# A change to a kernel

A Trainium2 kernel in raw Bass. Each change is traced through the code before it is run; then its result is given, and at the end why.

## The inputs

The reference program's inputs, by name, type and shape:

~~~text
x: float32 [64, 256, 256]
ctx_1024: float32 [64, 77, 256]
g_xattn: float32 [1]
g_ffn: float32 [1]
L0_xattn_Wq: float32 [256, 256]
L0_xattn_Wkv: float32 [256, 512]
L0_xattn_Wfc: float32 [256, 256]
L0_xattn_fc_b: float32 [256]
L0_xattn_qn_w: float32 [64]
L0_xattn_kn_w: float32 [64]
L0_ffn_Wr: float32 [8, 256]
L0_ffn_We: float32 [8, 256, 256]
~~~

## The kernel

This version passes the check below. Parts that the changes do not touch are left out, as marked.

~~~python
from contextlib import ExitStack
import concourse.bass as bass
from concourse import mybir
F32 = mybir.dt.float32
F32R = mybir.dt.float32r
BF16 = mybir.dt.bfloat16
ALU = mybir.AluOpType
ACT = mybir.ActivationFunctionType
AX = mybir.AxisListType
P = 128
B, LQ, D = 64, 256, 256
LK = 77
H, DH = 4, 64
# ... lines 14 to 16 left out
KC = D // P
BP = 2
PAIRS = B // BP
SUB = LQ // P
T = BP * SUB
TOK = T * P
HK = H * LK
PC = -(-HK // P)
CTX_ROWS = B * LK
# ... lines 26 to 34 left out
def v_pieces():
    for h in range(H):
        row = h * LK
        while row < (h + 1) * LK:
            c = row // P
            end = min((h + 1) * LK, (c + 1) * P)
            yield V_BLOCKS.index((c, h // 2)), row - c * P, row - h * LK, end - row, h
# ... lines 42 to 48 left out
    def __init__(self, sem, per_pair, unit=1):
        self.sem, self.per_pair, self.unit = sem, per_pair, unit
    def at(self, pair, k=None):
        return (pair.n * self.per_pair + (self.per_pair if k is None else k)) * self.unit
    def before(self, pair, back=1):
# ... lines 54 to 57 left out
def build(nc, x, ctx_in, g_xattn, g_ffn, Wq, Wkv, Wfc, fc_b, qn_w, kn_w, Wr, We, out):
    es = ExitStack()
    with es:
# ... lines 61 to 66 left out
        def sig(name, per_pair, unit=1):
            return Signal(sem(name), per_pair, unit)
        x_v = x.rearrange("(n b) (q s) d -> n q b (s d)", b=BP, s=SUB)
        out_v = out.rearrange("(n b) (q s) d -> n q b (s d)", b=BP, s=SUB)
# ... lines 71 to 73 left out
        kT_of = kT_d.rearrange("p m (n b k) -> n p b m k", b=BP, k=LK)
        v_of = v_d.rearrange("(n b k) a d -> n k a b d", b=BP, k=LK)
        ident = sb("ident", [P, P])
        before = sb("before", [P, P], BF16)
# ... lines 78 to 110 left out
        kd = sb("kd", [P, BP, KC, 2, LK])
        v_nat = sb("v_nat", [P, V_HELD, 2, D], F32R)
        vf = sb("vf", [P, 2 * BP, len(V_BLOCKS), P], F32R)
        qT = sb("qT", [P, KC, TOK])
        q_sq = sb("q_sq", [P, SUB, SUB * D])
        q_ss = sb("q_ss", [P, T * H])
        q_ve = sb("q_ve", [P, T * H])
        q_r = sb("q_r", [P, T, H])
        s_max = sb("s_max", [P, T, H])
        s_bias = sb("s_bias", [P, T, H])
# ... lines 121 to 123 left out
        pT = sb("pT", [P, 2, BP, PC, SUB, P], F32R)
        oT = sb("oT", [P, 2, KC, TOK], F32R)
        x1 = sb("x1", [P, 2, T, D])
        stats2 = sb("stats2", [P, T, 6])
        mv2 = sb("mv2", [P, T, 2])
        ve2 = sb("ve2", [P, T])
        rstd2 = sb("rstd2", [P, T])
        shift2 = sb("shift2", [P, T])
        xn2 = sb("xn2", [P, T, D])
        x2T = sb("x2T", [P, 2, 2, KC, TOK], F32R)
        lgT = sb("lgT", [2 * E, TOK])
        lg = sb("lg", [P, T, E])
        lg_lo = sb("lg_lo", [P, T, E])
        lg2 = sb("lg2", [P, T, E])
        eq = sb("eq", [P, T, E])
        rank = sb("rank", [P, T, E])
        first = sb("first", [P, T])
        top = sb("top", [P, 2, T])
        mask = sb("mask", [P, 2, T, E])
        both = sb("both", [P, T, E], BF16)
        gap = sb("gap", [P, T])
        egap = sb("egap", [P, T])
        den = sb("den", [P, T])
        w_top = sb("w_top", [P, 2, T])
        g_part = sb("g_part", [P, 2, T, E])
        g_all = sb("g_all", [P, T, E])
        gate = sb("gate", [P, 2, T, E])
        acc_v = ctx_sb[:, 0:T]
        a_out = sb("a_out", [P, 2, E // 2, D])
        a_sum = sb("a_sum", [P, 2, D])
        y = ctx_sb[:, T:2 * T]
        bkA, bkB, bkC, bkD, bkE, bkF = (bank(f"bk{c}") for c in "ABCDEF")
        bkM = [bank("bkM0"), bank("bkM1")]
        lgT_ps = bkC[0:2 * E, :]
        lg_ps = bkC[:, 0:T * 2 * E].rearrange("p (t a e) -> p t a e", a=2, e=E)
        pos_ps = bkC[:, T * 2 * E:T * 3 * E]
        front_banks = [bkA, bkB]
        front_banks_in_fill = [bkM[0], bkM[1]]
        kv_banks_in_fill = [bkD, bkE, bkM[0], bkM[1]]
        s_bank = [bkA, bkB, bkD, bkE]
        o_bank = [bkF, bkC]
        fc_bank = [bkA, bkB]
        x2T_bank = [bkF, bkC]
        ROUTE_HALF, GAP_STEP, ROUTE_STEPS = 7, 9, 14
        w_in = sem("w_in")
        stage_in = [sem(f"stage_in{n}") for n in range(6)]
        stage_used = sem("stage_used")
        const_ready = sem("const_ready")
        tanh_ready = sem("tanh_ready")
        hi_ready = sem("hi_ready")
        setup_v = sem("setup_v")
        waits_alone = sem("waits_alone")
        x_in = [sem("x_in0"), sem("x_in1")]
        ctx_in_sem = [sem("ctx_in0"), sem("ctx_in1")]
        ctx_late_in = [sem("ctx_late_in0"), sem("ctx_late_in1")]
        y_out = [sig("y_out0", 1, 16), sig("y_out1", 1, 16)]
        stats1_done = sig("stats1_done", 4)
        var1_done = sig("var1_done", 5)
        rstd1_done = sig("rstd1_done", 1)
        shift1_done = sig("shift1_done", 1)
        xn1_done = sig("xn1_done", T)
        xb_done = sig("xb_done", T)
        xT_ps = sig("xT_ps", KC)
        xT_hi = sig("xT_hi", KC)
        xT_lo = sig("xT_lo", KC)
        cT_ps, cT_hi, cT_lo = sem("cT_ps"), sem("cT_hi"), sem("cT_lo")
        kv_ps = sem("kv_ps")
        k_sq_done, k_ss_done, k_ve_done, k_r_done = sem("k_sq_done"), sem("k_ss_done"), sem("k_ve_done"), sem("k_r_done")
        kn_done = sem("kn_done")
        v_hi, v_lo = sem("v_hi"), sem("v_lo")
        kT_ps, kT_copied = sem("kT_ps"), sem("kT_copied")
        v_stored = [sem(f"v_stored{i}") for i in range(V_HELD)]
        kT_stored = [sem(f"kT_stored{i}") for i in range(K_HELD)]
        V_PIECES = list(v_pieces())
        v_put = sig("v_put", 2 * len(V_PIECES), 16)
        kd_in = sig("kd_in", 2 * KC, 16)
        q_ps = sig("q_ps", SUB)
        q_sq_done = sig("q_sq_done", SUB)
        q_nat_done = sig("q_nat_done", SUB)
        q_ss_done = sig("q_ss_done", SUB)
        qT_ps = sig("qT_ps", SUB)
        qT_done = sig("qT_done", SUB)
# ... lines 206 to 213 stand in the diff
        pT_ps = sig("pT_ps", T)
        pT_hi = sig("pT_hi", T)
        pT_lo = sig("pT_lo", T)
        o_ps = sig("o_ps", BP)
        o_hi = sig("o_hi", BP)
        o_lo = sig("o_lo", BP)
        fc_ps = sig("fc_ps", 2)
        x1_done = sig("x1_done", 2)
        stats2_done = sig("stats2_done", T)
        var2_done = sig("var2_done", T + 1)
        rstd2_done = sig("rstd2_done", 1)
        shift2_done = sig("shift2_done", 1)
        xn2_done = sig("xn2_done", T)
        x2T_ps = sig("x2T_ps", KC)
        x2T_hi = sig("x2T_hi", KC)
        x2T_lo = sig("x2T_lo", KC)
        lgT_ready = sig("lgT_ready", 1)
        lgT_copied = sig("lgT_copied", 1)
        lg_done = sig("lg_done", 1)
        lg_lo_done = sig("lg_lo_done", 1)
        top2 = sig("top2", ROUTE_STEPS)
        egap_done = sig("egap_done", 1)
        GATE_STEPS = 8
        gate_chain = sig("gate_chain", GATE_STEPS)
        pos_done = sig("pos_done", 1)
        CH = T * E // 2
        moe_ps = sig("moe_ps", CH)
        v_added = sig("v_added", CH)
        a_ready = sig("a_ready", CH // 2)
        a_summed = sig("a_summed", 3 * T)
        y_done = [sig(f"y_done{t}", 1) for t in range(T)]
        def chunked(a, n):
# ... lines 246 to 254 left out
              tanh_g[:, 1:2], we[:, :, k].rearrange("p a (e f) -> p a e f", f=D)) for k in range(KC)]
        FRONT_WEIGHTS = 4
        UNGATED = 2
        STAGE0_USERS = 3
        SLOTS = T * E // 2
        def block_rows(c):
            return min(P, CTX_ROWS - c * P)
        def stored(c, held):
            return 16 * (c // held + 1)
        def in_fill(c):
            return c < FILL_BLOCKS
        def cT_psum(c):
            bank = ((bkF, bkC)[c % 2] if in_fill(c) else bkE)
            return bank[:, 0:KC * P].rearrange("p (k r) -> p k r", k=KC)
        def kT_psum(c):
            bank = kv_bank(c) if in_fill(c) else bkE
            return bank[:, 0:KC * P].rearrange("p (m r) -> p m r", m=KC)
        def kv_bank_of(c):
            if not in_fill(c):
                return 0
            return 2 + c % 2 if c >= TWO_BANKS else c % 4
        def kv_bank(c):
            return kv_banks_in_fill[kv_bank_of(c)]
        def kv_bank_user_before(c):
            same = [b for b in range(c) if kv_bank_of(b) == kv_bank_of(c)]
            return same[-1] if same else None
        def ctx_rows_of(c):
            return ctx_sb[:, c % CTX_HELD] if in_fill(c) else ctx_late[:, c % 2]
        def block_of(f):
            c = FILL_BLOCKS - 1 + f.n
            return c if 1 <= f.n and c < BLOCKS else None
        def last_block(f):
            return ((f.n + 1) * BP * LK - 1) // P
# ... lines 288 to 293 stand in the diff
            return o_bank[b][:].rearrange("p (m q) -> p m q", m=KC)
        def front_bank(f, i):
            return (front_banks_in_fill if f.n == 1 else front_banks)[i]
        def qT_half(f, i):
            return front_bank(f, i)[:].rearrange("p (m c) -> p m c", m=KC)
        def product(out, pairs):
            terms = [(l[a], r[b]) for l, r in pairs for a, b in SPLIT_TERMS]
            for i, (l, r) in enumerate(terms):
                mm = nc.tensor.matmul(out, l, r, start=(i == 0), stop=(i == len(terms) - 1))
            return mm
        ZEROS, BIAS_G, SETUP_V = 3, 4, 5
        def tile_before_last(m, t):
            other = y_done[(t + 2) % T]
            return other.before(m) if t < 2 else other.at(m)
        LEAD = 2
        def chunk_of(k, m, p):
            c = k + LEAD
            return (m, c) if c < SLOTS else (p, c - SLOTS)
        def pipeline(engine, fill, step):
            def pair(n):
                return Pair(0, n) if n < PAIRS else None
            fill()
            for n in range(PAIRS):
                step(pair(n), pair(n + 1), pair(n + 2), pair(n + 3))
        block = es.enter_context(nc.Block())
        @block.sync
        def _(sp):
            def load(pair):
                for used in (xb_done, xn1_done):
                    sp.wait_ge(used.sem, used.before(pair, 2))
                    sp.sem_inc(waits_alone, 1)
                sp.dma_start(x_sb[:, pair.parity].rearrange("p (b s) d -> p b (s d)", b=BP),
                             x_v[pair.n]).then_inc(x_in[pair.parity], 16)
# ... lines 327 to 355 left out
            with nc.allow_non_contiguous_dma("small one-time loads"):
                for dst, src in ((tanh_g[:, 0:1], g_xattn.partition_broadcast(P)),
                                 (tanh_g[:, 1:2], g_ffn.partition_broadcast(P)),
                                 (bias_bc[:], fc_b.partition_broadcast(P)),
                                 (qk_w[0:DH, 0:1], qn_w.rearrange("(d o) -> d o", o=1)),
                                 (qk_w[DH:P, 0:1], qn_w.rearrange("(d o) -> d o", o=1)),
                                 (qk_w[0:DH, 1:2], kn_w.rearrange("(d o) -> d o", o=1)),
                                 (qk_w[DH:P, 1:2], kn_w.rearrange("(d o) -> d o", o=1))):
# ... lines 364 to 386 left out
            def put_k(f):
                stored_until(last_block(f))
                sp.wait_ge(s_ps.sem, s_ps.before(f))
                sp.sem_inc(waits_alone, 1)
                for j in range(2):
                    h = slice(j * DH, (j + 1) * DH)
                    for m in range(KC):
                        sp.dma_start(kd[h, :, m, j], kT_of[f.n][h, :, m]).then_inc(kd_in.sem, 16)
            def put_v(f):
                sp.wait_ge(o_ps.sem, o_ps.before(f))
                sp.sem_inc(waits_alone, 1)
                for block, row, k, n, h in V_PIECES:
                    for a in range(2):
                        sp.dma_start(vf[row:row + n, a * BP:(a + 1) * BP, block, (h % 2) * DH:(h % 2 + 1) * DH].bitcast(F32),
                                     v_of[f.n][k:k + n, a, :, h * DH:(h + 1) * DH]).then_inc(v_put.sem, 16)
            def store(pair, b):
                for t in range(b * SUB, (b + 1) * SUB):
                    sp.wait_ge(y_done[t].sem, y_done[t].at(pair))
                    sp.sem_inc(waits_alone, 1)
                sp.dma_start(out_v[pair.n][:, b], y[:, b * SUB:(b + 1) * SUB].rearrange("p s d -> p (s d)")
# ... lines 407 to 443 left out
            for b in range(BP):
                sp.wait_ge(y_out[b].sem, 16 * PAIRS)
        @block.gpsimd
        def _(pool):
# ... lines 448 to 475 left out
            def k_rsqrt(c):
                rows, at = block_rows(c), c % 2
                pool.wait_ge(k_ss_done, c + 1)
                nc.gpsimd.tensor_scalar(k_ve[0:rows, at], k_ss[0:rows, at], 1.0 / DH, EPS, ALU.mult, ALU.add
# ... lines 480 to 484 left out
            def q_rsqrt(f, i):
                pool.wait_ge(q_ve_done.sem, q_ve_done.at(f, i + 1))
                half = slice(i * SUB * H, (i + 1) * SUB * H)
                pow_m_half(q_r[:].rearrange("p t h -> p (t h)")[:, half], q_ve[:, half], SUB * H, P
                           ).then_inc(q_r_done.sem, 1)
            def normalise(f, t):
                pool.wait_ge(p_inv_done.sem, p_inv_done.at(f, t + 1))
                pr = probs[:, t, 0:HK].rearrange("p (h k) -> p h k", k=LK)
                nc.gpsimd.tensor_tensor(pr, pr, p_inv[:, t].unsqueeze(2).to_broadcast([P, H, LK]), ALU.mult
                                        ).then_inc(probs_done.sem, 1)
            def finish_tile(m, t):
# ... lines 496 to 507 left out
                pool.wait_ge(y_out[t // SUB].sem, y_out[t // SUB].before(m))
# ... lines 509 to 569 left out
        def _(act):
# ... lines 571 to 617 left out
                rows = block_rows(c)
                act.wait_ge(kT_ps, c + 1)
                if c >= K_HELD:
                    act.wait_ge(kT_stored[c % K_HELD], stored(c - K_HELD, K_HELD))
                copy(kT_sb[:, c % K_HELD, :, 0:rows],
                     kT_psum(c)[:, :, 0:rows],
                     scale=qk_w[:, 2:3]).then_inc(kT_copied, 1)
            def contexts(blocks):
                for i in blocks:
                    if i + 1 < FILL_BLOCKS:
                        ctx_hi(i + 1)
                    if i == 2:
                        act.wait_ge(setup_v, SETUP_V)
                    if i >= 2:
                        kT_part(i - 2)
                    if i < FILL_BLOCKS:
                        kv(i)
                    if i in HI_AT:
                        weights_hi([HI_AT[i]])
            def xT_part(f, k):
                act.wait_ge(xT_ps.sem, xT_ps.at(f, k + 1))
                act.wait_ge(q_ps.sem, q_ps.before(f))
                copy(xT[:, 0, k], front_bank(f, k)[:]).then_inc(xT_hi.sem, 1)
            def q(f, i):
                act.wait_ge(q_ps.sem, q_ps.at(f, i + 1))
                act.wait_ge(q_ss_done.sem, q_ss_done.before(f))
                nc.scalar.activation(q_sq[:, i], front_bank(f, i)[:], ACT.Square).then_inc(q_sq_done.sem, 1)
                act.wait_ge(xT_ps.sem, xT_ps.at(f))
                copy(q_nat[:, 2 * i:2 * i + 2], front_bank(f, i)[:].rearrange("p (t d) -> p t d", d=D)
                     ).then_inc(q_nat_done.sem, 1)
            def q_part(f, i):
                act.wait_ge(qT_ps.sem, qT_ps.at(f, i + 1))
# ... lines 650 to 661 stand in the diff
            def pT_part(f, t):
                act.wait_ge(pT_ps.sem, pT_ps.at(f, t + 1))
                act.wait_ge(o_ps.sem, o_ps.before(f))
                copy(pT[:, 0, t // SUB, :, t % SUB], p_chunks(t)).then_inc(pT_hi.sem, 1)
            def o_part(f, b):
                act.wait_ge(o_ps.sem, o_ps.at(f, b + 1))
                act.wait_ge(fc_ps.sem, fc_ps.before(f))
                copy(oT[:, 0, :, b * LQ:(b + 1) * LQ], o_half(b)).then_inc(o_hi.sem, 1)
            def x2T_part(p, k):
                act.wait_ge(x2T_ps.sem, x2T_ps.at(p, k + 1))
                act.wait_ge(moe_ps.sem, moe_ps.before(p, 2))
                act.wait_ge(lg_done.sem, lg_done.before(p, 2))
                copy(x2T[:, p.parity, 0, k], x2T_bank[k][:]).then_inc(x2T_hi.sem, 1)
            def logits(p):
                act.wait_ge(lgT_ready.sem, lgT_ready.at(p))
                act.wait_ge(lg_done.sem, lg_done.before(p))
                copy(lgT[:], lgT_ps).then_inc(lgT_copied.sem, 1)
            def router_exp(p):
                act.wait_ge(top2.sem, top2.at(p, GAP_STEP))
                act.wait_ge(gate_chain.sem, gate_chain.before(p))
                nc.scalar.activation(egap[:], gap[:], ACT.Exp).then_inc(egap_done.sem, 1)
            def experts(m, c):
                t = c // (E // 2)
                act.wait_ge(moe_ps.sem, moe_ps.at(m, c + 1))
                act.wait_ge(gate_chain.sem, gate_chain.at(m))
                act.wait_ge(y_done[(t + 2) % T].sem, tile_before_last(m, t))
                for i in range(2):
                    e = 2 * (c % (E // 2)) + i
                    ins = nc.scalar.activation(a_out[:, t % 2, (e // 4) * 2 + i],
                                               bkM[1][:, i * D:(i + 1) * D], ACT.Copy,
                                               scale=gate[:, m.parity, t, e:e + 1])
                ins.then_inc(a_ready.sem, 1)
# ... lines 694 to 824 left out
        def _(dve):
            dve.memset(kd[:].rearrange("p b c d e -> p (b c d e)"), 0.0).then_inc(setup_v, 1)
            dve.memset(vf[:].bitcast(F32).rearrange("p a b c -> p (a b c)"), 0.0).then_inc(setup_v, 1)
            dve.memset(probs[:, :, HK:PC * P], 0.0).then_inc(setup_v, 1)
            def gated_constants():
# ... lines 830 to 832 left out
                nc.vector.scalar_tensor_tensor(out=qk_w[:, 2:3], in0=qk_w[:, 0:1], scalar=float(DH) ** -0.5,
# ... lines 834 to 846 left out
            def expert_lo(k, ep):
                dve.wait_ge(hi_ready, FRONT_WEIGHTS + k + 1)
                pair = slice(ep * 2 * D, (ep + 1) * 2 * D)
# ... lines 850 to 877 left out
            def residual(p, i):
# ... lines 879 to 883 left out
                ts = slice(2 * i, 2 * i + 2)
                nc.vector.tensor_tensor(x1[:, p.parity, ts], fc_bank[i][:].rearrange("p (t d) -> p t d", d=D),
                                        xb[:, ts], ALU.add).then_inc(x1_done.sem, 1)
# ... lines 887 to 895 left out
            def kv(c):
# ... lines 897 to 900 left out
                nc.vector.tensor_reduce(k_ss[0:rows, c % 2], k_sq[0:rows, c % 3].rearrange("k (h d) -> k h d", d=DH),
                                        AX.X, ALU.add).then_inc(k_ss_done, 1)
                dve.wait_ge(v_hi, c + 1)
                v = v_nat[0:rows, c % V_HELD]
                lo(v[:, 1], kv_bank(c)[0:rows, D:2 * D], v[:, 0]).then_inc(v_lo, 1)
            def k_scale(c):
                rows = block_rows(c)
                dve.wait_ge(k_r_done, c + 1)
                nc.vector.tensor_tensor(
                    kn[0:rows, c % 3].rearrange("k (h d) -> k h d", d=DH),
                    kv_bank(c)[0:rows, 0:D].rearrange("k (h d) -> k h d", d=DH),
                    k_r[0:rows, c % 2].unsqueeze(2).to_broadcast([rows, H, DH]), ALU.mult).then_inc(kn_done, 1)
            def contexts(blocks):
                for i in blocks:
                    if i + 1 < FILL_BLOCKS:
                        ctx_lo(i + 1)
                    if 1 <= i < FILL_BLOCKS + 1:
                        k_scale(i - 1)
                    if i < FILL_BLOCKS:
                        kv(i)
                    if i in HI_AT:
                        weights_lo([HI_AT[i]])
            def xT_part(f, k):
                dve.wait_ge(xT_hi.sem, xT_hi.at(f, k + 1))
                lo(xT[:, 1, k], front_bank(f, k)[:], xT[:, 0, k]).then_inc(xT_lo.sem, 1)
            def q_sums(f, i):
                dve.wait_ge(q_sq_done.sem, q_sq_done.at(f, i + 1))
                dve.wait_ge(q_ve_done.sem, q_ve_done.before(f))
                nc.vector.tensor_reduce(q_ss[:, i * SUB * H:(i + 1) * SUB * H],
                                        q_sq[:, i].rearrange("p (g d) -> p g d", d=DH), AX.X, ALU.add
                                        ).then_inc(q_ss_done.sem, 1)
            def q_mean(f, i):
                dve.wait_ge(q_ss_done.sem, q_ss_done.at(f, i + 1))
                dve.wait_ge(q_r_done.sem, q_r_done.before(f))
                dve.wait_ge(exp_done.sem, exp_done.before(f))
# ... lines 936 to 949 stand in the diff
                nc.vector.reciprocal(p_inv[:, t], p_sum[:, t]).then_inc(p_inv_done.sem, 1)
            def pT_part(f, t):
                dve.wait_ge(pT_hi.sem, pT_hi.at(f, t + 1))
                lo(pT[:, 1, t // SUB, :, t % SUB], p_chunks(t), pT[:, 0, t // SUB, :, t % SUB]
                   ).then_inc(pT_lo.sem, 1)
            def o_part(f, b):
                dve.wait_ge(o_hi.sem, o_hi.at(f, b + 1))
                batch = slice(b * LQ, (b + 1) * LQ)
                lo(oT[:, 1, :, batch], o_half(b), oT[:, 0, :, batch]).then_inc(o_lo.sem, 1)
            def x2T_part(p, k):
                dve.wait_ge(x2T_hi.sem, x2T_hi.at(p, k + 1))
                lo(x2T[:, p.parity, 1, k], x2T_bank[k][:], x2T[:, p.parity, 0, k]).then_inc(x2T_lo.sem, 1)
            def route(p, i):
                steps = [0 if i == 0 else ROUTE_HALF]
                def after():
                    dve.wait_ge(top2.sem, top2.at(p, steps[0]))
                def did(ins):
                    steps[0] += 1
                    ins.then_inc(top2.sem, 1)
                def bc(a):
                    return a.unsqueeze(2).to_broadcast([P, T, E])
                weight = first_weight[:].unsqueeze(1).to_broadcast([P, T, E])
                if i == 0:
                    dve.wait_ge(lg_done.sem, lg_done.at(p))
                    dve.wait_ge(gate_chain.sem, gate_chain.before(p))
                    dve.wait_ge(pos_done.sem, pos_done.before(p))
                    nc.vector.tensor_copy(lg_lo[:], lg_ps[:, :, 1]).then_inc(lg_lo_done.sem, 1)
                    dve.wait_ge(lg_lo_done.sem, lg_lo_done.at(p))
                    did(nc.vector.tensor_tensor(lg[:], lg_ps[:, :, 0], lg_lo[:], ALU.add))
                cur = (lg, lg2)[i]
                after()
                did(nc.vector.tensor_reduce(top[:, i], cur[:], AX.X, ALU.max))
# ... lines 982 to 989 left out
                did(nc.vector.tensor_reduce(first[:], rank[:], AX.X, ALU.max))
# ... lines 991 to 1015 left out
            def kept_gates(p):
# ... lines 1017 to 1020 left out
                for b in range(BP):
                    nc.vector.scalar_tensor_tensor(
                        out=gate[:, p.parity, b * SUB:(b + 1) * SUB],
                        in0=pos_ps.rearrange("p (s b e) -> p b s e", s=SUB, b=BP)[:, b], scalar=float(CAP),
                        in1=g_all[:, b * SUB:(b + 1) * SUB], op0=ALU.is_lt, op1=ALU.mult
# ... lines 1026 to 1046 left out
            def slot(k, m, p, f):
# ... lines 1048 to 1060 left out
                    if p:
                        residual(p, 1)
                    chunk(k, m, p)
                if k == 3:
                    if p:
                        ln2_shift(p)
                    if f and block_of(f):
                        kv(block_of(f))
                if k == 4:
                    if f:
                        xT_part(f, 0)
                        xT_part(f, 1)
                    chunk(k, m, p)
                if k == 5 and f and block_of(f):
                    k_scale(block_of(f))
                if k == 6:
                    if f:
                        q_sums(f, 0)
                        q_mean(f, 0)
                    chunk(k, m, p)
                    if p:
                        x2T_part(p, 0)
                        x2T_part(p, 1)
                if k == 7 and f:
                    q_sums(f, 1)
                    q_mean(f, 1)
                if k == 8:
                    chunk(k, m, p)
                if k == 9:
                    if f:
                        row_max(f, 0)
                    if p:
# ... lines 1093 to 1104 stand in the diff
                        route(p, 1)
                    if f:
                        inverse(f, 2)
                if k == 12:
                    chunk(k, m, p)
                    if f:
                        inverse(f, 3)
                if k == 13 and f:
                    pT_part(f, 0)
                    pT_part(f, 1)
                if k == 14:
                    if p:
                        gates(p)
                        kept_gates(p)
                    if f and f.n > 0:
                        pT_part(f, 2)
                        pT_part(f, 3)
                    chunk(k, m, p)
                    if f:
                        o_part(f, 0)
            def first_round(f, g):
                weights_lo([0])
                ctx_lo(0)
                gated_constants()
                contexts(range(0, 2))
                ln1(f)
                contexts(range(2, 3))
                ln1_shift(f)
                xT_part(f, 0)
                xT_part(f, 1)
                contexts(range(3, 4))
                q_sums(f, 0)
                q_mean(f, 0)
                contexts(range(4, 5))
                q_sums(f, 1)
                q_mean(f, 1)
                contexts(range(5, SCORE_BLOCK))
                ln1(g)
                row_max(f, 0)
# ... lines 1144 to 1150 stand in the diff
                inverse(f, T - 1)
                for t in range(T):
                    pT_part(f, t)
                xT_part(g, 0)
                xT_part(g, 1)
                o_part(f, 0)
            def second_round(p, f):
                o_part(p, 1)
                if block_of(f):
                    ctx_lo(block_of(f))
                q_sums(f, 0)
                q_mean(f, 0)
                if block_of(f):
                    kv(block_of(f))
                residual(p, 0)
                residual(p, 1)
                if block_of(f):
                    k_scale(block_of(f))
                q_sums(f, 1)
                q_mean(f, 1)
                ln2_shift(p)
                for ep in range(E // 2):
                    expert_lo(0, ep)
                expert_lo(1, 0)
                expert_lo(1, 1)
                x2T_part(p, 0)
                x2T_part(p, 1)
# ... lines 1178 to 1185 stand in the diff
                route(p, 1)
                inverse(f, 2)
                inverse(f, 3)
                gates(p)
                for t in range(T):
                    pT_part(f, t)
                kept_gates(p)
                experts(p, 0)
                o_part(f, 0)
            def fill():
                first_round(Pair(0, 0), Pair(0, 1))
                second_round(Pair(0, 0), Pair(0, 1))
            def step(m, p, f, ahead):
                for k in range(SLOTS):
                    slot(k, m, p, f)
            pipeline(dve, fill, step)
        @block.tensor
        def _(pe):
            pe.wait_ge(const_ready, 4 + E + 3)
            def moe(m, c):
                t, ep = c // (E // 2), c % (E // 2)
                if c == 0:
                    pe.wait_ge(stage_used, FRONT_WEIGHTS + KC * (E // 2))
                    pe.wait_ge(x2T_lo.sem, x2T_lo.at(m))
                if c % 2 == 0:
                    pe.wait_ge(v_added.sem, v_added.at(m, c))
                else:
                    pe.wait_ge(a_ready.sem, a_ready.at(m, c // 2))
                lhs = x2T[:, m.parity]
                product(bkM[c % 2][:], [
                    ([lhs[:, a, k, t * P:(t + 1) * P] for a in range(2)],
                     [we[:, a, k, ep * 512:(ep + 1) * 512] for a in range(2)]) for k in range(KC)]).then_inc(moe_ps.sem, 1)
            def fc(p, i):
                pe.wait_ge(o_lo.sem, o_lo.at(p, i + 1))
                for t in range(2 * i, 2 * i + 2):
                    mm = product(fc_bank[i][:, (t % 2) * D:(t % 2 + 1) * D], [
                        ([oT[:, a, m, t * P:(t + 1) * P] for a in range(2)],
                         [wfc[:, a, m] for a in range(2)]) for m in range(KC)])
                mm.then_inc(fc_ps.sem, 1)
# ... lines 1225 to 1252 left out
                    tr = pe.transpose(kT_psum(c)[:, m, 0:rows], kn[0:rows, c % 3, m * P:(m + 1) * P],
                                      ident[0:rows, 0:rows])
                tr.then_inc(kT_ps, 1)
            def contexts(blocks):
                for i in blocks:
                    if i + 1 < FILL_BLOCKS:
                        ctx_transpose(i + 1)
                    if 2 <= i < FILL_BLOCKS + 2:
                        k_transpose(i - 2)
                    if i < FILL_BLOCKS:
                        kv(i)
            def x_transpose(f):
                pe.wait_ge(xn1_done.sem, xn1_done.at(f))
                if f.n != 1:
                    pe.wait_ge(x1_done.sem, x1_done.before(f))
                for k in range(KC):
                    for t in range(T):
                        tr = pe.transpose(front_bank(f, k)[:, t * P:(t + 1) * P], xn1[:, t, k * P:(k + 1) * P],
                                          ident[:])
                    tr.then_inc(xT_ps.sem, 1)
            def q(f, i):
                pe.wait_ge(xT_lo.sem, xT_lo.at(f))
                for t in range(2 * i, 2 * i + 2):
                    mm = product(front_bank(f, i)[:, (t % 2) * D:(t % 2 + 1) * D], [
                        ([xT[:, a, k, t * P:(t + 1) * P] for a in range(2)],
                         [wq[:, a, k] for a in range(2)]) for k in range(KC)])
                mm.then_inc(q_ps.sem, 1)
            def q_transpose(f, i):
                pe.wait_ge(q_nat_done.sem, q_nat_done.at(f, i + 1))
                pe.wait_ge(q_sq_done.sem, q_sq_done.at(f, i + 1))
                for m in range(KC):
                    for j in range(SUB):
                        tr = pe.transpose(qT_half(f, i)[:, m, j * P:(j + 1) * P],
                                          q_nat[:, 2 * i + j, m * P:(m + 1) * P], ident[:])
                tr.then_inc(qT_ps.sem, 1)
            def scores(f, t):
                if t == 2 and block_of(f):
                    pe.wait_ge(v_lo, block_of(f) + 1)
# ... lines 1291 to 1303 stand in the diff
            def attend(f, m, b, p):
                if m == 0:
                    pe.wait_ge(v_put.sem, v_put.at(f))
                    pe.wait_ge(pT_lo.sem, pT_lo.at(f, SUB * (b + 1)))
                    if p and b == 0:
                        pe.wait_ge(x2T_lo.sem, x2T_lo.at(p))
                    elif p:
                        pe.wait_ge(gate_chain.sem, gate_chain.at(p))
                mm = product(o_bank[b][:, m * LQ:(m + 1) * LQ], [
                    ([vf[:, a * BP + b, block] for a in range(2)],
                     [pT[:, a, b, c].rearrange("k s q -> k (s q)") for a in range(2)])
                    for block, (c, heads) in enumerate(V_BLOCKS) if heads == m])
                if m == KC - 1:
                    mm.then_inc(o_ps.sem, 1)
            def x2_transpose(p, k):
                pe.wait_ge(xn2_done.sem, xn2_done.at(p))
                pe.wait_ge(o_lo.sem, o_lo.at(p))
                for t in range(T):
                    tr = pe.transpose(x2T_bank[k][:, t * P:(t + 1) * P], xn2[:, t, k * P:(k + 1) * P],
                                      ident[:])
                tr.then_inc(x2T_ps.sem, 1)
            def logits(p):
                pe.wait_ge(x2T_lo.sem, x2T_lo.at(p))
                for k in range(KC):
                    for a in range(2):
                        mm = pe.matmul(lgT_ps, wr[:, k].rearrange("p a e -> p (a e)"), x2T[:, p.parity, a, k],
                                       start=(k == 0 and a == 0), stop=(k == KC - 1 and a == 1))
                mm.then_inc(lgT_ready.sem, 1)
            def logits_transpose(p):
                pe.wait_ge(lgT_copied.sem, lgT_copied.at(p))
                pe.sem_inc(waits_alone, 1)
                for t in range(T):
                    tr = pe.transpose(lg_ps[:, t].rearrange("p a e -> p (a e)"), lgT[:, t * P:(t + 1) * P],
                                      ident[0:2 * E, 0:2 * E])
                tr.then_inc(lg_done.sem, 1)
            def positions(p):
                pe.wait_ge(top2.sem, top2.at(p))
                mk = both[:].rearrange("p (b s) e -> p s b e", s=SUB)
                pe.matmul(pos_ps[:, 0:BP * E], before[:], mk[:, 0], start=True, stop=False)
                pe.matmul(pos_ps[:, 0:BP * E], before[:], mk[:, 1], start=False, stop=True)
                pe.matmul(pos_ps[:, BP * E:], upto[:], mk[:, 0], start=True, stop=False)
                pe.matmul(pos_ps[:, BP * E:], before[:], mk[:, 1], start=False, stop=True).then_inc(pos_done.sem, 1)
            def slot(k, m, p, f):
                pair, c = chunk_of(k, m, p)
                if pair:
                    moe(pair, c)
                if k == 0 and f and block_of(f):
                    ctx_transpose(block_of(f))
                if k == 1 and p:
                    fc(p, 0)
                    fc(p, 1)
                if k == 2 and f and block_of(f):
                    kv(block_of(f))
                if k == 3 and f:
                    x_transpose(f)
                if k == 5:
                    if f:
                        q(f, 0)
                    if p:
                        x2_transpose(p, 0)
                        x2_transpose(p, 1)
                if k == 6 and f:
                    if block_of(f):
                        k_transpose(block_of(f))
                    q_transpose(f, 0)
                    q(f, 1)
                if k == 7:
                    if f:
                        q_transpose(f, 1)
                    if p:
                        logits(p)
# ... lines 1375 to 1384 stand in the diff
                    if p:
                        positions(p)
                    if f:
                        p_transpose(f, 0)
                        p_transpose(f, 1)
                if k == 14 and f:
                    if f.n > 0:
                        p_transpose(f, 2)
                        p_transpose(f, 3)
                    attend(f, 0, 0, p)
                    attend(f, 1, 0, p)
                if k == 15 and f:
                    attend(f, 0, 1, p)
                    attend(f, 1, 1, p)
            def first_round(f, g):
                for _ in range(17):
                    pe.matmul(bkA[:, 0:P], ident[:], ident[:], start=True, stop=True)
                ctx_transpose(0)
                pe.wait_ge(stage_used, 1)
                contexts(range(0, 3))
                x_transpose(f)
                contexts(range(3, 4))
                pe.wait_ge(stage_used, UNGATED)
                q(f, 0)
                contexts(range(4, 5))
                q(f, 1)
                q_transpose(f, 0)
                contexts(range(5, 6))
                q_transpose(f, 1)
                contexts(range(6, SCORE_BLOCK))
                pe.wait_ge(kT_copied, TWO_BANKS - 2)
                for t in range(T):
                    scores(f, t)
                contexts(range(SCORE_BLOCK, FILL_BLOCKS + 2))
                pe.wait_ge(kT_copied, FILL_BLOCKS)
                x_transpose(g)
                pe.wait_ge(setup_v, ZEROS)
                for t in range(T):
                    p_transpose(f, t)
                for b in range(BP):
                    attend(f, 0, b, None)
                    attend(f, 1, b, None)
                if block_of(g):
                    ctx_transpose(block_of(g))
            def second_round(p, f):
                q(f, 0)
                if block_of(f):
                    kv(block_of(f))
                pe.wait_ge(stage_used, FRONT_WEIGHTS)
                fc(p, 0)
                fc(p, 1)
                q(f, 1)
                q_transpose(f, 0)
                if block_of(f):
                    k_transpose(block_of(f))
                q_transpose(f, 1)
# ... lines 1441 to 1448 stand in the diff
                moe(p, 1)
                for t in range(T):
                    p_transpose(f, t)
                positions(p)
                for b in range(BP):
                    attend(f, 0, b, p)
                    attend(f, 1, b, p)
            def fill():
                first_round(Pair(0, 0), Pair(0, 1))
                second_round(Pair(0, 0), Pair(0, 1))
            def step(m, p, f, ahead):
                for k in range(SLOTS):
                    slot(k, m, p, f)
            pipeline(pe, fill, step)
INPUTS = ["x", "ctx_1024", "g_xattn", "g_ffn", "L0_xattn_Wq", "L0_xattn_Wkv", "L0_xattn_Wfc",
          "L0_xattn_fc_b", "L0_xattn_qn_w", "L0_xattn_kn_w", "L0_ffn_Wr", "L0_ffn_We"]
def kernel(**inputs):
    import numpy as np
    import concourse.bacc as bacc
    from concourse.bass_utils import run_bass_kernel_spmd
    nc = bacc.Bacc("TRN2", target_bir_lowering=False, num_devices=1)
    arrays, args = {}, []
    for name in INPUTS:
        a = np.ascontiguousarray(inputs[name])
        arrays[f"in_{name}"] = a
        args.append(nc.dram_tensor(f"in_{name}", a.shape, mybir.dt.from_np(a.dtype), kind="ExternalInput").ap())
    out = nc.dram_tensor("out", (B, LQ, D), F32, kind="ExternalOutput").ap()
    build(nc, *args, out)
    result = run_bass_kernel_spmd(nc, [arrays], core_ids=[0])
    return result.results[0]["out"]
~~~

## The check

Each version is built for the chip and then run in the instruction-level simulator with its race detector on. The run must end, and the outputs must be finite and agree with the reference within bounds. A version can fail by a data race, a semaphore race, a deadlock, NaN or inf, wrong values, a read of memory that it has not written, or a refusal by the build. The simulator fills memory that was never written with NaN and refuses most reads of bytes that still belong to an earlier tile. The race detector takes semaphore waits and drains, with what follows from them, as order. Queue order serves between TensorE's matmuls and transposes, except in the row-tile case below; on another engine it does not order a compute instruction's write after an earlier compute instruction's read, whatever the distance. It also counts as data races, when nothing orders them, two engines on one PSUM bank and 32-partition quadrant, reads included; two matmuls from different row tiles of one tiling mode into one bank and quadrant; and two Pool instructions in which different Q7 cores both read or both write the same 16 partitions, the cores being counted from each operand's start partition. A wait on an engine's compute instruction covers its earlier compute instructions. Most reads of SBUF or PSUM bytes last written under another tensor's name are refused, padding included.

## Change 1, to the kernel above

~~~diff
--- before.py
+++ after.py
@@ -206,8 +206,8 @@
         q_ve_done = sig("q_ve_done", SUB)
         q_r_done = sig("q_r_done", SUB)
         s_ps = sig("s_ps", T)
-        s_max_done = sig("s_max_done", T)
-        s_bias_done = sig("s_bias_done", T)
+        s_max_done = sig("s_max_done", 2 * BP)
+        s_bias_done = sig("s_bias_done", BP)
         exp_done = sig("exp_done", T)
         p_inv_done = sig("p_inv_done", T)
         probs_done = sig("probs_done", T)
@@ -288,6 +288,9 @@
         TWO_BANKS, SCORE_BLOCK = 8, 10
         HI_AT = {1: 1, 6: 2, 7: 3}
         LN1_STATS, LN1_SHIFT, LN1_ROWS = 1, 2, 2
+        def head_scores(t, j):
+            cols = t % SUB * 2 * LK
+            return s_bank[t // SUB * SUB + j][:, cols:cols + 2 * LK].rearrange("p (m k) -> p m k", m=KC)
         def p_chunks(t):
             return s_bank[t][:, 0:PC * P].rearrange("p (c q) -> p c q", c=PC)
         def o_half(b):
@@ -650,12 +653,12 @@
                 act.wait_ge(s_ps.sem, s_ps.before(f))
                 copy(qT[:, :, i * LQ:(i + 1) * LQ], qT_half(f, i)).then_inc(qT_done.sem, 1)
             def exps(f, t):
-                act.wait_ge(s_bias_done.sem, s_bias_done.at(f, t + 1))
+                act.wait_ge(s_bias_done.sem, s_bias_done.at(f, t // SUB + 1))
                 if t == 0:
                     act.wait_ge(pT_ps.sem, pT_ps.before(f))
                 for h in range(H):
                     ins = nc.scalar.activation(probs[:, t, h * LK:(h + 1) * LK],
-                                               s_bank[t][:, h * LK:(h + 1) * LK], ACT.Exp,
+                                               head_scores(t, h % 2)[:, h // 2], ACT.Exp,
                                                scale=q_r[:, t, h:h + 1], bias=s_bias[:, t, h:h + 1],
                                                accum_out=p_sum[:, t, h:h + 1])
                 ins.then_inc(exp_done.sem, 1)
@@ -936,14 +939,18 @@
                 half = slice(i * SUB * H, (i + 1) * SUB * H)
                 nc.vector.tensor_scalar(q_ve[:, half], q_ss[:, half], 1.0 / DH, EPS, ALU.mult, ALU.add
                                         ).then_inc(q_ve_done.sem, 1)
-            def row_max(f, t):
-                dve.wait_ge(s_ps.sem, s_ps.at(f, t + 1))
+            def row_max(f, b):
+                dve.wait_ge(s_ps.sem, s_ps.at(f, SUB * (b + 1)))
                 dve.wait_ge(exp_done.sem, exp_done.before(f))
-                nc.vector.tensor_reduce(s_max[:, t], s_bank[t][:, 0:HK].rearrange("p (h k) -> p h k", k=LK),
-                                        AX.X, ALU.max).then_inc(s_max_done.sem, 1)
-                dve.wait_ge(s_max_done.sem, s_max_done.at(f, t + 1))
-                dve.wait_ge(q_r_done.sem, q_r_done.at(f, t // SUB + 1))
-                nc.vector.scalar_tensor_tensor(out=s_bias[:, t], in0=s_max[:, t], scalar=-1.0, in1=q_r[:, t],
+                ts = slice(b * SUB, (b + 1) * SUB)
+                for j in range(2):
+                    nc.vector.tensor_reduce(
+                        s_max[:, ts].rearrange("p t (m j) -> p j t m", j=2)[:, j],
+                        s_bank[b * SUB + j][:, 0:SUB * 2 * LK].rearrange("p (t m k) -> p t m k", t=SUB, m=KC),
+                        AX.X, ALU.max).then_inc(s_max_done.sem, 1)
+                dve.wait_ge(s_max_done.sem, s_max_done.at(f, 2 * (b + 1)))
+                dve.wait_ge(q_r_done.sem, q_r_done.at(f, b + 1))
+                nc.vector.scalar_tensor_tensor(out=s_bias[:, ts], in0=s_max[:, ts], scalar=-1.0, in1=q_r[:, ts],
                                                op0=ALU.mult, op1=ALU.mult).then_inc(s_bias_done.sem, 1)
             def inverse(f, t):
                 dve.wait_ge(exp_done.sem, exp_done.at(f, t + 1))
@@ -1093,12 +1100,10 @@
                         route(p, 0)
                     if f:
                         row_max(f, 1)
-                        row_max(f, 2)
                         inverse(f, 0)
                 if k == 10:
                     chunk(k, m, p)
                     if f:
-                        row_max(f, 3)
                         inverse(f, 1)
                 if k == 11:
                     if p:
@@ -1144,7 +1149,8 @@
                 ln1_shift(g)
                 contexts(range(SCORE_BLOCK, SCORE_BLOCK + 1))
                 for t in range(1, T):
-                    row_max(f, t)
+                    if t < BP:
+                        row_max(f, t)
                     contexts(range(SCORE_BLOCK + t, SCORE_BLOCK + t + 1))
                     inverse(f, t - 1)
                 contexts(range(SCORE_BLOCK + T, FILL_BLOCKS + 1))
@@ -1178,8 +1184,7 @@
                 row_max(f, 0)
                 expert_lo(1, 2)
                 expert_lo(1, 3)
-                for t in range(1, T):
-                    row_max(f, t)
+                row_max(f, 1)
                 inverse(f, 0)
                 route(p, 0)
                 inverse(f, 1)
@@ -1291,13 +1296,16 @@
                 if t == 3 and block_of(f):
                     pe.wait_ge(kT_copied, block_of(f) + 1)
                 pe.wait_ge(kd_in.sem, kd_in.at(f))
-                pe.wait_ge(qT_done.sem, qT_done.at(f, 1 if t == 0 else SUB))
+                pe.wait_ge(qT_done.sem, qT_done.at(f, t // SUB + 1))
                 for m in range(KC):
-                    mm = pe.matmul(s_bank[t][:, m * 2 * LK:(m + 1) * 2 * LK], qT[:, m, t * P:(t + 1) * P],
-                                   kd[:, t // SUB, m].rearrange("p j k -> p (j k)"), start=True, stop=True)
+                    for j in range(2):
+                        h = slice(j * DH, (j + 1) * DH)
+                        mm = pe.matmul(head_scores(t, j)[:, m], qT[h, m, t * P:(t + 1) * P], kd[h, t // SUB, m, j],
+                                       start=True, stop=True)
                 mm.then_inc(s_ps.sem, 1)
             def p_transpose(f, t):
                 pe.wait_ge(probs_done.sem, probs_done.at(f, t + 1))
+                pe.wait_ge(exp_done.sem, exp_done.at(f, t // SUB * SUB + SUB))
                 for c in range(PC):
                     tr = pe.transpose(s_bank[t][:, c * P:(c + 1) * P], probs[:, t, c * P:(c + 1) * P], ident[:])
                 tr.then_inc(pT_ps.sem, 1)
@@ -1375,10 +1383,10 @@
                 if k == 8:
                     if f:
                         scores(f, 0)
+                        scores(f, 1)
                     if p:
                         logits_transpose(p)
                 if k == 9 and f:
-                    scores(f, 1)
                     scores(f, 2)
                     scores(f, 3)
                 if k == 13:
@@ -1441,8 +1449,9 @@
                 x2_transpose(p, 0)
                 x2_transpose(p, 1)
                 scores(f, 0)
+                scores(f, 1)
                 logits(p)
-                for t in range(1, T):
+                for t in range(SUB, T):
                     scores(f, t)
                 logits_transpose(p)
                 moe(p, 0)
~~~

### Trace

1. Hunks in order.
 - Signals: `s_max_done` has `2 * BP` = 4 counts per pair, `s_bias_done` has `BP` = 2.
 - `head_scores(t, j)`: bank `s_bank[t // 2 * 2 + j]`, columns from `(t % 2) * 154`, viewed as (m, k).
 - ACT `exps`: waits on the batch's bias and reads head h from `head_scores(t, h % 2)[:, h // 2]`.
 - DVE `row_max(f, b)`: two reductions and one bias per batch. Calls at k = 9 and 10 and in both fill rounds shrink to two per pair.
 - PE `scores`: `qT_done` wait becomes `at(f, t // SUB + 1)`; each m splits into two 64-row matmuls.
 - PE `p_transpose`: added wait on `exp_done`.
 - PE slots: `scores(f, 1)` moves from slot 9 to slot 8. Second round: tiles 0 and 1 before `logits(p)`, tiles 2 and 3 after.

2. Bank map. `s_bank = [bkA, bkB, bkD, bkE]`. Before, tile t wrote only `s_bank[t]`. Now tile 0 writes A columns 0:154 (j=0) and B columns 0:154 (j=1); tile 1 writes A and B columns 154:308. Tiles 2 and 3 do the same in D and E. The end, 308 of 512 fp32, fits one bank.

3. Are the heads right? Chunk m holds heads 2m and 2m+1 in rows 0:64 and 64:128, so h = 2m + j. `exps` uses j = h % 2, m = h // 2. For h=3, tile 1, that is bank B, columns 154+77 to 308. `put_k` fills `kd[h, :, m, j]` with the same rows, so the zero half is no longer needed. Both operands start at partition 0 or both at 64, and 64 rows give row tiles 0 and 64. The values agree.

4. Do two row tiles meet in one bank inside `scores`? Row tile 0 goes only to A or D, row tile 64 only to B or E. The PSUM page of the Trainium skill names two row tiles into one bank as a collision; here `s_bank[... + j]` separates them.

5. Reductions. `s_max[:, ts]` rearranged to `p j t m` and cut at j is [P, 2, 2]. The input is [P, t, m, k] = [P, 2, 2, 77], reduced over k. Each instruction has one PSUM input and an SBUF output, which is legal. Counts: b=0 waits `s_ps` 4n+2, then `s_max_done` 4n+2; b=1 waits 4n+4 for both. Bias reads `q_r[:, ts]` after `q_r_done.at(f, b + 1)`. `exps` for t = 0, 1 waits bias 2n+1, for t = 2, 3 waits 2n+2. Four and two increments per pair match the declarations.

6. Does a probability transpose overwrite scores still to be read? `p_transpose(f, 0)` writes A, which also holds tile 1's even heads. The new wait is `exp_done.at(f, 2)` for tiles 0 and 1 and `at(f, 4)` for tiles 2 and 3. Both exps of a batch are finished, and with them the maxima. No cycle is visible: `exps` needs `s_bias_done`, which needs only scores.

7. Earlier users of A and B against the new first write, the steady loop. For f.n = 2, `front_bank(f, 1)` is bkB. PE slot 7 runs `q_transpose(f, 1)`, which writes all 512 columns of B through `qT_half(f, 1)` and increments `qT_ps` to 2n+2 = 6. ACT `q_part(f, 1)` waits `qT_ps.at(f, 2)` = 6, then reads B: `copy(qT[:, :, i * LQ:(i + 1) * LQ], qT_half(f, i)).then_inc(qT_done.sem, 1)`, giving `qT_done` = 6.
 PE slot 8 runs `scores(f, 0)`. Its wait is `qT_done.at(f, 1)` = 5, met by the copy of half 0 out of A. Its j = 1 matmul then writes B columns 0:154. The old code waited for 5 only at tile 0, which touched A alone; tile 1, the first writer of B, waited for 6. So the ACT read of B and the PE write of B have lost their direct edge.

8. Does another wait between `q_transpose(f, 1)` and that matmul cover the copy?
 - `kd_in.at(f)`: `put_k` waits on stored blocks and `s_ps.before(f)`, neither of which is this pair's query copy.
 - `moe` in slot 8 has c = 10 and waits `v_added.at(m, 10)`, from DVE chunks. Before `chunk(6)`, which brings that count, the DVE ran `q_sums(f, 0)`, which waits on the `ACT.Square` of half 0. That Square comes before `q_transpose(f, 1)` can start, so before the copy as well. The body of `chunk` is left out.
 - `logits(p)` in slot 7 waits `x2T_lo.at(p)`, a DVE product of slot 6 after ACT's `x2T_part(p, 1)`. It would cover the copy only if ACT issued `q_part(f, 1)` before `x2T_part(p, 1)`. ACT's slot order is left out; x2T comes from PE slot 5 and the query transpose from slot 7, so the printed lines give no such order.
 - `q_transpose` precedes `scores` on PE, but that orders only PE's own writes, not ACT's read.
 No printed line closes this.

9. Same question in the fill. For f.n = 0 the copy also reads B, and contexts 6 to 9 plus `wait_ge(kT_copied, 6)` stand between; ACT's order there is left out. For f.n = 1 the query halves use `bkM`. B's previous reader is then `residual(p, 1)`, and `x2_transpose` before `scores` waits `xn2_done.at(p)`, computed from x1. That one is ordered.

10. D and E. `t == 2` waits `v_lo` for D; `t == 3` waits `kT_copied, block_of(f) + 1` for E, where `kT_psum` puts a late block. Tile 2 now writes E at j = 1 before that wait. Is it covered? `qT_done.at(f, 2)` covers ACT's earlier instructions, so it depends on whether `kT_part` precedes `q_part(f, 1)` on ACT, in left-out lines. It is a second possible race of the same kind, less sure than step 7. In the first round `kT_copied` >= 6 covers blocks 4 and 5, the last in D and E.

11. Weighing. Arithmetic, counts and liveness hold. The fault met first is bank B: `scores(f, 0)` writes it with only the first-half `qT_done` behind it, while `q_part(f, 1)` may still be reading. It is an unordered pair and a PE/ACT conflict in one bank and quadrant. Bank E under tile 2 ranks second. The forecast is a data race; only an unusual ACT order in the unseen lines would avert it.

Verdict before the run: it fails with a data race (chance of passing: 6 in 100).

### Result

The version failed with a data race.

~~~text
PsumBankConflict: PSUM bank conflict (core 0): Activation READ(bkB) and the earlier PE WRITE(bkB) both use PSUM bank 1, partitions 0-31, and nothing orders them: the earlier instruction is PE instruction #541 and engine Activation is only synchronized with PE instructions through #527.
Prior Instruction I-16924 :  PE Matmult out=[dt.float32@bkB_set+77:[[512, 128], [1, 77]]] in=[dt.float32@kd_set+39655:[[616, 64], [1, 77]], dt.float32@qT_set+66048:[[1024, 64], [1, 128]]] start_tensor_calc=True stop_tensor_calc=True tile_size=(64, 128) tile_position=(64, 0)  update:S[s_ps]++1
Current Instruction I-5123 : ACT Activation wait:S[s_ps]>=8 out=[dt.float32@qT_set+256:[[1024, 128], [512, 2], [1, 256]]] in=[dt.float32@bkB_set:[[512, 128], [1, 512]], 0, 1, 0] func=ActivationFunctionType.Copy  update:S[qT_done]++1
~~~

## Trying a fix

Step 7 found it: `s_ps` >= 8 places the `qT_set+256` read at f.n = 2, half 1; PE #541 at row tile 64 writes `bkB_set+77`, still unordered. Waiting for both halves supplies the edge. Step 10's printed slip, tile 2 entering bkE before the `kT_copied` wait, is mended too.

~~~diff
--- before.py
+++ after.py
@@ -1294,8 +1294,8 @@
                 if t == 2 and block_of(f):
                     pe.wait_ge(v_lo, block_of(f) + 1)
-                if t == 3 and block_of(f):
+                if t == 2 and block_of(f):
                     pe.wait_ge(kT_copied, block_of(f) + 1)
                 pe.wait_ge(kd_in.sem, kd_in.at(f))
-                pe.wait_ge(qT_done.sem, qT_done.at(f, t // SUB + 1))
+                pe.wait_ge(qT_done.sem, qT_done.at(f))
                 for m in range(KC):
                     for j in range(2):
~~~

Tile 0 now waits for `qT_done` = 3n+3 - n, that is 2n+2, before touching A or B, and tile 2 waits for `v_lo` and `kT_copied` before D or E. Tiles 1 and 3 already waited so, and each batch's maxima need both tiles, so these waits add no cycle. Counts stay put. The risk is a second race or a deadlock of the change itself through left-out ACT lines; a pass is likely. Chance of passing: 86 in 100.

The patched version passed the check.

The run confirms that the patched order satisfies the check; it was not run on a chip. The patch cures the fault. It gives up the overlap of tile 0's bkA matmuls with the copy of query half 1. The bkE wait was not tested alone, and no printed message shows that it was needed. "`qT_done` = 3n+3 - n" is false: `at(f)` is 2n+2. "Tiles 1 and 3 already waited so" fails for tile 1: the failing version let it pass at 2n+1.

## Why change 1 failed

The deciding rule, in the check and on the PSUM page of the Trainium skill, forbids two engines on one bank and 32-partition quadrant with nothing to order them. Before the change tile 0 touched bkA alone, and tile 1, bkB's first score writer, waited for `SUB`. After it tile 0 writes bkB as well, with only the first half's `qT_done` behind it. A chip can be harmed: `PSUM_COLLISION`, or query values overwritten before they are copied.

The trace in hindsight. The forecast was right, and step 7 decided it. Step 6 says that `s_bias_done` "needs only scores", which is too short: `row_max` also waits on `q_r_done` and on `exp_done.before(f)`, though neither wait depends on this pair's probability transposes.

Step 8 rested on left-out ACT order and left-out `chunk` lines; the result settles that nothing there orders the copy before the write. On step 9's doubt, the printed message reports no conflict for pair 0, whose copy and score writes come earlier on both engines; the ACT lines that would explain this are left out. Step 10's possible second fault, tile 2 writing bkE before the `kT_copied` wait at t = 3, also leaned on unseen ACT order and was not run by itself. The patched version has that wait at `t == 2`, before bkE's first score write.

To carry over. When a change spreads one tile's PSUM output over two banks, find the new first writer of each bank and check that a wait, direct or through a chain, orders the other engines' earlier accesses to that bank before it, and not only before the old first writer.
